# A change to a kernel

A Trainium2 kernel in raw Bass. Each change is traced through the code before it is run; then its result is given, and at the end why.

## The inputs

The reference program's inputs, by name, type and shape:

~~~text
L0_attn_x: float32 [1, 2048, 256]
L0_attn_Wqkv: float32 [256, 768]
L0_attn_Wlr: float32 [256, 12]
L0_attn_Wm: float32 [256, 4]
L0_attn_bm: float32 [4]
L0_attn_Ws: float32 [256, 4]
L0_attn_bs: float32 [4]
L0_attn_Wo: float32 [256, 256]
L0_attn_w0: float32 [4, 64, 64]
L0_attn_w1: float32 [4, 64, 64]
L0_attn_w2: float32 [4, 64, 64]
L0_attn_o_norm_g: float32 [64]
L0_attn_qk_scale: float32 [256, 2]
L0_attn_qk_offset: float32 [256, 2]
L0_ffn_gate_w: float32 [32, 256]
L0_ffn_gate_bias: float32 [32]
L0_ffn_fc1_w: float32 [128, 256]
L0_ffn_fc2_w: float32 [256, 128]
L0_ffn_w1: float32 [32, 128, 128]
L0_ffn_w2: float32 [32, 128, 128]
L0_ffn_shared_up_w: float32 [512, 256]
L0_ffn_shared_down_w: float32 [256, 512]
~~~

## The kernel

This version passes the check below. Parts that the changes do not touch are left out, as marked.

~~~python
import math
from contextlib import ExitStack
import concourse.bass as bass
from concourse import mybir
ALU = mybir.AluOpType
ACT = mybir.ActivationFunctionType
F32 = mybir.dt.float32
I32 = mybir.dt.int32
U32 = mybir.dt.uint32
AX_X = mybir.AxisListType.X
P = 128
D = 256
KT = D // P
HD = 64
NH = 4
G = 2
AHD = 128
NAH = D // AHD
# ... lines 19 to 38 left out
NS = [(4.0848, -6.8946, 2.927), (3.9505, -6.3029, 2.6377), (3.7418, -5.5913, 2.3037),
      (2.8769, -3.1427, 1.2046), (2.8366, -3.0525, 1.2012)]
NI = len(NS)
LR, MOM, SCL, GATE, SMALL = 0, 12, 16, 20, 52
class Expect:
    def __init__(self, eng, sem, name, first=1, step=1):
        self.eng, self.sem, self.step, self.due = eng, sem, step, first
    def wait(self, skip=0):
        self.eng.wait_ge(self.sem, self.due)
        self.due += self.step + skip
def tiles_of(n):
    return [0] if n == 0 else [t for t in (2 * n - 1, 2 * n) if t < 16]
def build(nc, x, wall_d, rows_d, wo, fast_d, affine_d, fc1T, fc2T, e1T, e2T, upT, downT, ident_d, fixed_d, out):
    T = x.shape[0]
    NT = T // P
    LAST = NT - 1
# ... lines 55 to 61 left out
    with ExitStack() as ctx:
# ... lines 63 to 66 left out
        def sem(name):
            return ctx.enter_context(nc.semaphore(name))
# ... lines 69 to 84 left out
        ident = sb("ident", [P, P])
# ... lines 86 to 88 left out
        affine = sb("affine", [P, NAH, 4])
# ... lines 90 to 102 left out
        X = [XX[g][:, :, :].rearrange("p b c -> p (b c)")[:, HD:4 * HD].rearrange("p (w c) -> p w c", w=3) for g in range(G)]
# ... lines 104 to 124 left out
        raw = sb("raw", [P, 3 * D])
        sig = sb("sig", [P, 3 * D])
        sl = sb("sl", [P, 3 * D])
        sq8 = sb("sq8", [P, 2 * D])
        r8 = sb("r8", [P, 4, 8])
        qkn = sb("qkn", [P, 2 * D])
# ... lines 131 to 138 left out
        qkT = sb("qkT", [P, 4, P])
# ... lines 140 to 143 left out
        to = sb("to", [P, D])
        tsq = sb("tsq", [P, D])
# ... lines 146 to 148 left out
        aqT = sb("aqT", [P, NAH, P])
        akT = sb("akT", [P, NAH, 2, P])
        vw = sb("vw", [P, 2, D])
        sm = sb("sm", [P, NAH, 2, P])
        pr = sb("pr", [P, NAH, 2, P])
        prT = sb("prT", [P, NAH, 2, P])
        r2 = sb("r2", [P, 4, 2])
        att = sb("att", [P, D])
# ... lines 157 to 169 left out
        before = sb("before", [P, P])
# ... lines 171 to 187 left out
        CC = [ctx.enter_context(nc.psum_tensor(f"CC{g}", [P, 1024], F32)) for g in range(G)]
        CA = [CC[g][:, 0:512] for g in range(G)]
        CB = [CC[g][:, 512:1024] for g in range(G)]
# ... lines 191 to 204 left out
        M0 = bank("M0")
        M1 = bank("M1")
        HB = bank("HB")
        YB = bank("YB")
        def per_group(name):
            return [sem(f"{name}{g}") for g in range(G)]
        e_ident = sem("ident_in")
        e_eye = sem("eye_ready")
        e_const, e_later, e_ffn_w, e_ttw, e_init = (sem(n) for n in (
            "first_const_in", "later_const_in", "ffn_weights_in", "fast_weights_in", "init"))
        e_x0, e_x1, e_x2 = sem("x_tile0_in"), sem("x_near_in"), sem("x_far_in")
        e_stored = [sem(f"stored{b}") for b in range(2)]
        e_stats, e_veps, e_rstd, e_shift, e_xn = (sem(n) for n in ("stats", "veps", "rstd", "shift", "xn_ready"))
        e_pt, e_xnT, e_pqa, e_pqb = (sem(n) for n in ("xn_turned", "xnT_ready", "qk_projected", "v_projected"))
        e_rawqk, e_rawv, e_z, e_sgs = (sem(n) for n in ("raw_qk", "raw_v", "z_ready", "sigmoids"))
        e_slqk, e_slv, e_sq8, e_ss8, e_n8, e_r8 = (sem(n) for n in ("silu_qk", "silu_v", "sq8", "ss8", "n8", "r8"))
        e_qkn, e_mm, e_mmc = (sem(n) for n in ("qkn_ready", "mom_summed", "mom_mean"))
        e_pnv, e_pnqk, e_vT, e_qkT = (sem(n) for n in ("v_turned", "qkn_turned", "vT_ready", "qkT_ready"))
        e_lt, e_ex, e_ln, e_lr, e_kl = (sem(n) for n in ("lr_steps", "lr_exp", "lr_ln", "lr_ready", "kl_ready"))
        e_k, e_kc, e_kd, e_ku, e_dgr = (per_group(n) for n in ("k_side", "k_copied", "k_steps", "k_u", "dgba"))
        e_dw, e_G, e_s3, e_ssb, e_sst, e_pw, e_x = (per_group(n) for n in ("dw", "G", "s3", "ssb", "sst", "pw", "X"))
# ... lines 226 to 228 left out
        e_qs, e_gsig, e_gt1, e_gh, e_qo, e_to = (sem(n) for n in ("q_side", "gate_sig", "gt1", "gh", "q_out", "to_copied"))
        e_msq, e_rms, e_tf, e_ttt = (sem(n) for n in ("ms", "rms", "ttt_steps", "ttt_ready"))
        e_at, e_aT, e_win, e_as, e_sm, e_nb, e_pr = (sem(n) for n in ("raw_turned", "aT", "window", "scores", "masked", "negmax", "probs"))
        e_ap, e_prT, e_av, e_at2, e_comb, e_ct, e_combT = (sem(n) for n in ("probs_turned", "prT", "att_pv", "att_steps", "comb", "comb_turned", "combT"))
        e_mask = sem("mask_ready")
        e_rt, e_gl, e_scores, e_pre = (sem(n) for n in ("route_steps", "logits", "gate_scores", "gate_products"))
        e_jrow = sem("jrow")
        e_zeroed, e_scat = sem("rows_zeroed"), sem("rows_scattered")
        e_tile, e_rows, e_gate = ([sem(f"{n}{b}") for b in range(RING)] for n in (
            "tile_weights_in", "tile_rows_in", "gate_rows"))
        e_xst, e_xsT, e_h, e_hs, e_hw, e_y, e_yo = (sem(n) for n in (
            "rows_turned", "xsT_ready", "h", "h_relu_sq", "h_weighted", "y", "y_copied"))
# ... lines 241 to 247 stand in the diff
        def turned(t):
            return 1 if t == 0 else 2 + (t - 1) // 2
        SLOTS = sorted([(s, "shared", q) for q, s in enumerate(SHARED)] + [(FIRST + n, "rows", n) for n in range(UNITS)])
# ... lines 251 to 272 left out
        def _(sp):
            xv = x.rearrange("(t p) d -> p t d", p=P)
            sp.dma_start(x_all[:, 0, :], x[0:P, :]).then_inc(e_x0, 16)
            sp.dma_start(ident[:, :], ident_d[:, :]).then_inc(e_ident, 16)
            for dst, src in ((wall[:, :, :], wall_d[:, :, :]),
                             (rows[:, :], rows_d.partition_broadcast(P))):
                sp.dma_start(dst, src).then_inc(e_const, 16)
            sp.dma_start(x_all[:, 1:5, :], xv[:, 1:5, :]).then_inc(e_x1, 16)
            for dst, src in ((fixed[:, :, :], fixed_d[:, :, :]), (affine[:, :, :], affine_d[:, :, :]),
                             (wo_s[:, :, :], wo.rearrange("(k p) n -> p k n", p=P))):
                sp.dma_start(dst, src).then_inc(e_later, 16)
# ... lines 284 to 332 left out
        def _(pool):
# ... lines 334 to 359 left out
            def prep_n8(m):
                pool.wait_ge(e_ss8, m + 1)
                power(r8[:, 1, :], r8[:, 0, :], half, 8).then_inc(e_n8, 1)
            def prep_kl(m):
# ... lines 364 to 366 left out
                kk = qkn[:, D:2 * D].rearrange("p (h c) -> p h c", c=HD)
                vv = sl[:, 2 * D:3 * D].rearrange("p (h c) -> p h c", c=HD)
                for dst, src, n in ((kl0, kk, 0), (kl2, kk, 2), (vl1, vv, 1)):
                    ins = pool.tensor_tensor(dst[:, :, :], src, lr[:, :, n:n + 1].to_broadcast([P, NH, HD]), ALU.mult)
                ins.then_inc(e_kl, 1)
            def window(m):
                pool.wait_ge(e_as, m)
                pool.wait_ge(e_av, m)
                pool.wait_ge(e_rawv, m + 1)
                pool.tensor_copy(akT[:, :, 0, :], akT[:, :, 1, :])
# ... lines 377 to 382 stand in the diff
                pool.tensor_copy(mask[:, 0, :], mask_prev[:, :]).then_inc(e_mask, 1)
            def k_u(i, g):
# ... lines 385 to 395 left out
            def body(i, last):
                if last:
# ... lines 398 to 403 left out
                move(i, "key side", 4)
                for g in range(G):
# ... lines 406 to 413 stand in the diff
                        fill[st] = fill.get(st, []) + [lambda n=n: prep_rstd(n)]
                for st in range(4 * NI):
                    for f in fill.get(st, []):
# ... lines 417 to 419 left out
                move(i, "row norm", 2 * NT if i == LAST - 1 else 3)
            def move(i, behind, count):
                order = ("key side", "momentum norm", "output norm", "key norm", "row norm")
                at = (i, order.index(behind))
# ... lines 424 to 430 stand in the diff
                row_pow(0, g)
            prep_n8(0)
# ... lines 433 to 437 left out
            for i in range(1, LAST):
                body(i, False)
            body(LAST, True)
        @block.scalar
        def _(act):
            for g in range(G):
                act.dma_start(Wn[g][:, :, :], fast_d[g]).then_inc(e_ttw, 16)
            for dst, src in ((gf_s[:, :, 0:P], fc1T.rearrange("(k p) n -> p k n", p=P)),
                             (gf_s[:, :, P:P + E], wall_d[:, :, 3 * D + GATE:3 * D + SMALL]),
                             (up_s[:, :, :], upT.rearrange("(k p) n -> p k n", p=P))):
                act.dma_start(dst, src).then_inc(e_ffn_w, 16)
            for dst, src in ((down_s[:, :, :], downT.rearrange("(k p) n -> p k n", p=P)), (fc2_s[:, :], fc2T)):
                act.dma_start(dst, src).then_inc(e_ffn_w, 16)
            def a(out_, in_, func, **kw):
                return nc.scalar.activation(out_, in_, func, **kw)
# ... lines 453 to 459 left out
            def ln_xnT(n):
                act.wait_ge(e_pt, n + 1)
                t = tiles_of(n)
                src = (M0 if n == 0 else HB)[:, 0:len(t) * D]
                a(xnT_all[:, t[0]:t[-1] + 1, :, :].rearrange("p n k c -> p (n k c)"), src, ACT.Copy).then_inc(e_xnT, 1)
            def gate_out(n):
# ... lines 466 to 469 left out
                a(lg[:, 2 * n:2 * n + 2, :], v[:, :, P:P + E], ACT.Copy).then_inc(e_gl, 1)
# ... lines 471 to 473 left out
            def prep_qk(m):
# ... lines 475 to 477 left out
                a(sig[:, 0:2 * D], M0[:, :], ACT.Sigmoid)
                a(raw[:, 0:2 * D], M0[:, :], ACT.Copy).then_inc(e_rawqk, 1)
            def prep_v(m):
                act.wait_ge(e_pqb, m + 1)
                act.wait_ge(e_win, 2 * m)
                a(sig[:, 2 * D:3 * D], M1[:, 0:D], ACT.Sigmoid)
                a(raw[:, 2 * D:3 * D], M1[:, 0:D], ACT.Copy).then_inc(e_rawv, 1)
            def prep_small(m):
                act.wait_ge(e_z, m + 1)
                act.wait_ge(e_ttt, m)
                a(sgs[:, :], z[:, MOM:GATE], ACT.Sigmoid).then_inc(e_sgs, 1)
            def prep_sq8(m):
                act.wait_ge(e_slqk, m + 1)
                a(sq8[:, :], sl[:, 0:2 * D], ACT.Square).then_inc(e_sq8, 1)
            def prep_vT(m):
                act.wait_ge(e_pnv, m + 1)
# ... lines 494 to 500 stand in the diff
            def lr_ln(m):
                act.wait_ge(e_lt, 3 * m + 2)
                a(lt[:, 3, :], lt[:, 2, :], ACT.Ln).then_inc(e_ln, 1)
            def k_side(i, g):
                act.wait_ge(e_k[g], i + 1)
                a(ks[g][:, 0, :], CB[g][:, 0:P], ACT.Sigmoid)
                a(ks[g][:, 1:3, :].rearrange("p w c -> p (w c)"), CB[g][:, P:3 * P], ACT.Copy).then_inc(e_kc[g], 1)
            def xt(i, g, it):
                act.wait_ge(e_t[g], i + 1)
                a(XT[g][:, :, :].rearrange("p w c -> p (w c)"), CA[g][:, 0:2 * P], ACT.Copy).then_inc(e_xt[g], 1)
            def ns_x(i, g, it):
                act.wait_ge(e_prod[g], 3 * NI * i + 3 * it + 3)
                if it < NI - 1:
                    a(XX[g][:, :, :], BOTH[g], ACT.Copy).then_inc(e_x[g], 1)
                else:
                    a(X[g][:, :, :], PROD[g], ACT.Copy).then_inc(e_x[g], 1)
            def w_T(m, g):
                act.wait_ge(e_wt[g], m + 1)
                for h in range(2):
                    c = slice(h * HD, (h + 1) * HD)
                    ins = a(WT[g][c, :, c], CA[g][0:HD, 0:3 * P].rearrange("p (w c) -> p w c", w=3)[:, :, c], ACT.Copy)
                ins.then_inc(e_WT[g], 1)
            def gate_sig(i):
                act.wait_ge(e_qs, i + 1)
                a(gsig[:, :, :], M0[:, :].rearrange("p (g w t) -> p g w t", g=G, w=2)[:, :, 0, :], ACT.Sigmoid)\
# ... lines 526 to 531 stand in the diff
                u, kind, n = h_unit(i, k)
                if u is None:
                    return
# ... lines 535 to 539 left out
                a(flat, HB[:, :], ACT.Relu).then_inc(e_hs, 1)
            def h_sq(i, k):
# ... lines 542 to 546 left out
                a(flat, flat, ACT.Square).then_inc(e_hs, 1)
            def y_side(i, k):
# ... lines 549 to 551 left out
                if kind == "rows" and n % HALVES == HALVES - 1:
# ... lines 553 to 556 left out
                    a(yo[done % 2][:, :], YB[:, 0:P], ACT.Copy).then_inc(e_yo, 1)
                if j is not None:
                    if j >= 2:
                        act.wait_ge(e_h, at_slot[FIRST + HALVES * (j - 1) - 1][0] + 1)
                    a(xsT[j % 2][:, :], YB[:, P:2 * P], ACT.Copy).then_inc(e_xsT, 1)
# ... lines 562 to 579 left out
            def probs(i):
                act.wait_ge(e_nb, i + 1)
                for h in range(NAH):
                    ins = a(pr[:, h].rearrange("p w k -> p (w k)"), sm[:, h].rearrange("p w k -> p (w k)"), ACT.Exp,
                            bias=r2[:, 1, h:h + 1], scale=ATT_SCALE, accum_out=r2[:, 2, h:h + 1])
# ... lines 585 to 591 stand in the diff
            def last_yT(n):
                act.wait_ge(e_yt, n + 1)
                a(yT[:, :, :].rearrange("p n c -> p (n c)"), HB[:, 0:2 * P], ACT.Copy).then_inc(e_yT, 1)
            def body(i, last):
                if last:
                    gate_sig(i)
# ... lines 598 to 605 stand in the diff
                    return
                m = i + 1
                k_side(i, 0)
# ... lines 609 to 614 left out
                def to_exp():
# ... lines 616 to 619 left out
                fill = {0: [lambda: h_slot(i, 1)], 1: [lambda: y_slot(i, 2)], 2: [lambda: q_out(i)], 3: [lambda: h_slot(i, 2)],
                        4: [lambda: prep_qk(m)], 6: [lambda: prep_v(m), lambda: h_first(i, 3)],
                        7: [lambda: prep_small(m), lambda: h_sq(i, 3), lambda: y_slot(i, 3)],
                        8: [lambda: prep_sq8(m)], 9: [lambda: prep_vT(m), lambda: y_slot(i, 4), to_exp],
                        10: [lambda: h_first(i, 4)], 11: [lambda: lr_exp(m), lambda: h_sq(i, 4)], 12: [lambda: prep_qkT(m)],
                        13: [lambda: probs(i), lambda: y_slot(i, 5)], 14: [lambda: h_first(i, 5)],
                        15: [lambda: lr_ln(m), lambda: probs_T(i)], 16: [lambda: h_sq(i, 5)], 17: [to_sigmoid]}
# ... lines 627 to 633 stand in the diff
                        for g in range(G):
                            xt(i, g, st // 4)
                    if st % 4 == 3:
                        for g in range(G):
                            ns_x(i, g, st // 4)
                    for f in fill.get(st, []):
# ... lines 640 to 644 left out
                if i == LAST - 1:
# ... lines 646 to 670 left out
        def _(pe):
            x_turn = [Expect(pe, e_x[g], f"x_turn{g}") for g in range(G)]
# ... lines 673 to 680 left out
            def mm(out_, lhsT, rhs, start=True, stop=True):
                return pe.matmul(out_, lhsT, rhs, start=start, stop=stop)
# ... lines 683 to 700 left out
            def prefixes():
# ... lines 702 to 705 left out
                mm(YB[:, NT * NG:2 * NT * NG], ones[:, :], chosen).then_inc(e_pre, 1)
            def prep_qk(m):
                pe.wait_ge(e_xnT, turned(m))
                pe.wait_ge(e_gh, m)
                mm(M0[:, :], xnT_all[:, m, 0, :], wall[:, 0, 0:2 * D], True, False)
            def prep_qk_more(m):
                for k in range(1, KT):
                    ins = mm(M0[:, :], xnT_all[:, m, k, :], wall[:, k, 0:2 * D], False, k == KT - 1)
                ins.then_inc(e_pqa, 1)
            def prep_v(m):
                pe.wait_ge(e_to, m)
                for k in range(KT):
                    ins = mm(M1[:, 0:D + GATE], xnT_all[:, m, k, :], wall[:, k, 2 * D:3 * D + GATE], k == 0, k == KT - 1)
                ins.then_inc(e_pqb, 1)
            def prep_mom(m):
                pe.wait_ge(e_sgs, m + 1)
                mm(M1[:, 0:NH], ones[:, :], sgs[:, 0:NH]).then_inc(e_mm, 1)
            def prep_turn_v(m):
                pe.wait_ge(e_slv, m + 1)
                pe.wait_ge(e_rawqk, m + 1)
                for g in range(G):
                    ins = pe.transpose(M0[:, g * P:(g + 1) * P], sl[:, 2 * D + g * P:2 * D + (g + 1) * P], ident[:, :])
# ... lines 728 to 735 stand in the diff
                pe.wait_ge(e_qkT, i + 1)
                pe.wait_ge(e_vT, i + 1)
                pe.wait_ge(e_WT[g], i + 1)
                mm(CB[g][:, 0:2 * P], qkT[:, 2 + g, :], WT[g][:, W0:W2 + 1, :].rearrange("p w c -> p (w c)"))
                pe.wait_ge(e_bd[g], i + 1)
                mm(CB[g][:, 2 * P:3 * P], vT[:, g, :], W1BD[g][:, :]).then_inc(e_k[g], 1)
            def grads(i, g):
                if g == 0:
                    kl_in.wait()
                d_in[g].wait()
                for h in range(2):
                    c = slice(h * HD, (h + 1) * HD)
                    mm(CA[g][c, 0:HD], dga[g][:, c], kl0[:, 2 * g + h, :])
                    mm(CA[g][c, HD:2 * HD], dhb[g][:, c], kl2[:, 2 * g + h, :])
                    ins = mm(CA[g][c, 2 * HD:3 * HD], vl1[:, 2 * g + h, :], hid[g][:, c])
                ins.then_inc(e_dw[g], 1)
            def sums(i, g):
                pe.wait_ge(e_s3[g], 2 * i + 2)
                mm(CB[g][:, 0:3], bdones[:, :], r3[g][:, 0, :]).then_inc(e_ssb[g], 1)
            def ns_turn(g):
                x_turn[g].wait()
# ... lines 757 to 759 left out
            def ns_gram(g, it):
                if it:
                    x_turn[g].wait(skip=1 if it == NI - 1 else 0)
# ... lines 763 to 765 left out
                else:
                    xt_in[g].wait()
# ... lines 768 to 772 left out
            def ns_square(g, it):
                am_in[g].wait()
# ... lines 775 to 778 left out
            def ns_apply(g, it):
                mp_in[g].wait()
# ... lines 781 to 783 left out
                else:
                    for what, w, c in PAIRS:
# ... lines 786 to 789 left out
                        else:
                            half = other(c) if w else c
                            ins = mm(CC[g][half, at:at + HD], X[g][c, w, :], Mp[g][c, w, :])
                ins.then_inc(e_prod[g], 1)
            def turn_w(m, g):
                if isinstance(m, int):
                    if m == 0:
                        pe.wait_ge(e_ttw, 16 * G)
                    else:
                        pe.wait_ge(e_wn[g], m)
                else:
                    wn_in[g].wait()
                for w in range(3):
                    ins = pe.transpose(CA[g][0:HD, w * P:(w + 1) * P], Wn[g][:, w, :], ident[:, :])
                ins.then_inc(e_wt[g], 1)
            def q_side(i):
# ... lines 806 to 808 left out
                pe.wait_ge(e_qkT, i + 1)
                for g in range(G):
                    for n, w in enumerate((W0, W2)):
                        ins = mm(M0[:, (2 * g + n) * P:(2 * g + n + 1) * P], WT[g][:, w, :], qkT[:, g, :])
# ... lines 813 to 858 stand in the diff
            def turn_rows(j, s):
                b = j % RING
# ... lines 861 to 863 left out
                pe.transpose(YB[:, P:2 * P], xs[b][:, 0:P], ident[:, :]).then_inc(e_xst, 1)
            def shared_up(q):
                for c in range(SC):
                    for k in range(KT):
                        ins = mm(HB[:, c * P:(c + 1) * P], up_s[:, k, c * P:(c + 1) * P], xnT_all[:, q, k, :], k == 0, k == KT - 1)
# ... lines 869 to 900 left out
            def y_slot(i, k):
# ... lines 902 to 904 left out
                elif kind == "rows":
# ... lines 906 to 911 left out
                    for e in range(EU):
                        first, final = n % HALVES == 0 and e == 0, n % HALVES == HALVES - 1 and e == EU - 1
                        ins = mm(YB[:, 0:P], hb[u % RING][:, e, :], e2_s[b][:, n % HALVES * EU + e, :], first, final)
# ... lines 915 to 925 left out
                    gate_rows(n)
            def last_turn(n):
# ... lines 928 to 933 stand in the diff
            def last_fc2(n):
                pe.wait_ge(e_yT, n + 1)
                pe.wait_ge(e_fin, n)
                pe.wait_ge(e_sd, len(SHARED))
                for l in range(2):
                    ins = mm(YB[:, l * D:(l + 1) * D], yT[:, l, :], fc2_s[:, :])
                ins.then_inc(e_f2, 1)
            def out_wo(i):
                pe.wait_ge(e_combT, i + 1)
                pe.wait_ge(e_comb, i + 1)
                for k in range(KT):
                    ins = mm(M0[:, 0:D], combT[:, k, :], wo_s[:, k, :], k == 0, k == KT - 1)
                ins.then_inc(e_out, 1)
# ... lines 947 to 964 stand in the diff
                k_side(i, 0)
                k_side(i, 1)
                q_side(i)
                att_turn(i)
# ... lines 969 to 977 left out
                fill = {2: [lambda: q_out(i)], 3: [lambda: h_slot(i, 2)],
                        5: [lambda: prep_v(m)], 6: [lambda: h_slot(i, 3)], 7: [lambda: y_slot(i, 3)],
                        9: [lambda: prep_mom(m), lambda: prep_turn_v(m), lambda: y_slot(i, 4)], 10: [lambda: h_slot(i, 4)],
                        11: [lambda: att_scores(i, False)], 12: [lambda: prep_turn_qk(m)],
                        13: [lambda: y_slot(i, 5)], 14: [lambda: h_slot(i, 5)],
                        15: [lambda: att_turn_p(i, False)], 17: [lambda: att_pv(i)]}
# ... lines 984 to 992 stand in the diff
                        if st % 4 == 0:
                            if st == 0:
# ... lines 995 to 1004 left out
                            ns_apply(g, st // 4)
                    for f in fill.get(st, []):
# ... lines 1007 to 1016 stand in the diff
                h_slot(i, 7)
                turn_w(m, 1)
            ln_turned(0)
            for g in range(G):
                turn_w(0, g)
# ... lines 1022 to 1027 left out
            prep_turn_qk(0)
# ... lines 1029 to 1031 left out
            for i in range(1, LAST):
                body(i, False)
            body(LAST, True)
        @block.vector
        def _(dve):
# ... lines 1037 to 1049 left out
            def heads(t, n):
                return t.rearrange("p (h c) -> p h c", h=n)
# ... lines 1052 to 1077 left out
            def prep_z(m):
                dve.wait_ge(e_rawv, m + 1)
                nc.vector.tensor_tensor(z[:, :], M1[:, D:D + GATE], bias[:, 0:GATE], ALU.add).then_inc(e_z, 1)
            def prep_silu_qk(m):
                dve.wait_ge(e_rawqk, m + 1)
                nc.vector.tensor_tensor(sl[:, 0:2 * D], raw[:, 0:2 * D], sig[:, 0:2 * D], ALU.mult).then_inc(e_slqk, 1)
            def prep_silu_v(m):
                dve.wait_ge(e_kl, m)
                dve.wait_ge(e_pnv, m)
                nc.vector.tensor_tensor(sl[:, 2 * D:3 * D], raw[:, 2 * D:3 * D], sig[:, 2 * D:3 * D], ALU.mult)\
                    .then_inc(e_slv, 1)
            def prep_ss8(m):
                dve.wait_ge(e_sq8, m + 1)
                nc.vector.tensor_reduce(r8[:, 0, :], heads(sq8[:, :], 8), AX_X, ALU.add).then_inc(e_ss8, 1)
            def prep_qkn(m):
                dve.wait_ge(e_n8, m + 1)
                nc.vector.tensor_scalar(r8[:, 2, :], r8[:, 1, :], 1e-5, None, ALU.add).then_inc(e_r8, 1)
                dve.wait_ge(e_r8, 2 * m + 1)
                nc.vector.reciprocal(r8[:, 3, :], r8[:, 2, :]).then_inc(e_r8, 1)
# ... lines 1097 to 1104 stand in the diff
                    c = slice(h * HD, (h + 1) * HD)
                    ins = nc.vector.tensor_scalar(mmc[c, :], M1[c, h:NH:2], 1.0 / P, None, ALU.mult)
                ins.then_inc(e_mmc, 1)
            def lr_a(m):
                dve.wait_ge(e_z, m + 1)
                nc.vector.scalar_tensor_tensor(lt[:, 0, :], z[:, LR:MOM], -1.0, z[:, LR:MOM], ALU.mult, ALU.min).then_inc(e_lt, 1)
            def lr_b(m):
# ... lines 1112 to 1117 left out
                nc.vector.tensor_tensor(lt[:, 6, :], lt[:, 1, :], lt[:, 4, :], ALU.subtract).then_inc(e_lr_steps, 1)
                dve.wait_ge(e_lr_steps, 3 * m + 1)
                nc.vector.tensor_tensor(lt[:, 6, :], lt[:, 6, :], lt[:, 5, :], ALU.mult).then_inc(e_lr_steps, 1)
            def lr_c(m):
                dve.wait_ge(e_ln, m + 1)
                nc.vector.scalar_tensor_tensor(lt[:, 7, :], z[:, LR:MOM], 0.0, lt[:, 3, :], ALU.max, ALU.add)\
                    .then_inc(e_lr_steps, 1)
                dve.wait_ge(e_lr_steps, 3 * m + 3)
# ... lines 1126 to 1128 left out
            def k_side(i):
                tt, stt = nc.vector.tensor_tensor, nc.vector.scalar_tensor_tensor
                sg, hbm, dhi = ([ks[g][:, n, :] for g in range(G)] for n in range(3))
                def silu(g):
                    dve.wait_ge(e_kc[g], i + 1)
                    tt(kt[g][:, 0, :], CB[g][:, 0:P], sg[g], ALU.mult).then_inc(e_kd[g], 1)
# ... lines 1135 to 1163 left out
            def sum_copy(i, g):
                dve.wait_ge(e_ssb[g], i + 1)
                nc.vector.tensor_copy(r3[g][:, 1, :], CB[g][:, 0:3]).then_inc(e_sst[g], 1)
            def x_first(i):
                for g in range(G):
# ... lines 1169 to 1173 left out
                    nc.vector.tensor_tensor(X[g][:, :, :], Mom[g][:, :, :],
                                            r3[g][:, 1, :].unsqueeze(2).to_broadcast([P, 3, HD]), ALU.mult).then_inc(e_x[g], 1)
            def ns_consts():
                dve.wait_ge(e_ident, 16)
                nc.vector.tensor_tensor(eye[:, :], ident[:, 0:HD], ident[:, HD:P], ALU.add).then_inc(e_eye, 1)
# ... lines 1179 to 1182 left out
            def ns_a(i, g, it):
                dve.wait_ge(e_prod[g], 3 * NI * i + 3 * it + 1)
                if i == 0 and it == 0:
                    dve.wait_ge(e_eye, 1 + NI)
                nc.vector.tensor_tensor(Am[g][:, :, :], PROD[g], shifts[:, it, :].unsqueeze(1).to_broadcast([P, 3, HD]), ALU.add)\
                    .then_inc(e_am[g], 1)
            def ns_m(i, g, it):
                dve.wait_ge(e_prod[g], 3 * NI * i + 3 * it + 2)
# ... lines 1191 to 1197 left out
            def update(i, g):
                dve.wait_ge(e_x[g], (NI + 1) * i + NI + 1)
# ... lines 1200 to 1202 left out
            def renorm(m):
                for g in range(G):
                    dve.wait_ge(e_pw[g], 2 * m + 1)
                    nc.vector.tensor_scalar(r3[g][:, 4, :], r3[g][:, 4, :], 1e-5, None, ALU.add).then_inc(e_up[g], 1)
                    dve.wait_ge(e_up[g], 5 * m + 2)
                    nc.vector.reciprocal(r3[g][:, 5, :], r3[g][:, 4, :]).then_inc(e_up[g], 1)
                    dve.wait_ge(e_up[g], 5 * m + 3)
                    nc.vector.tensor_tensor(r3[g][:, 5, :], r3[g][:, 5, :], nrm[g][:, :], ALU.mult).then_inc(e_up[g], 1)
                    dve.wait_ge(e_up[g], 5 * m + 4)
                    nc.vector.tensor_tensor(Wn[g][:, :, :], Wn[g][:, :, :],
                                            r3[g][:, 5, :].unsqueeze(2).to_broadcast([P, 3, HD]), ALU.mult).then_inc(e_wn[g], 1)
# ... lines 1214 to 1221 left out
            def q_gate(i):
                dve.wait_ge(e_gsig, i + 1)
                v = M0[:, :].rearrange("p (g w t) -> p g w t", g=G, w=2)
                nc.vector.tensor_tensor(gt1[:, :, :], v[:, :, 0, :], gsig[:, :, :], ALU.mult).then_inc(e_gt1, 1)
# ... lines 1226 to 1232 stand in the diff
            def q_norm(i):
                nc.vector.tensor_tensor(r4[:, 2, :], z[:, SCL:GATE], sgs[:, SCL - MOM:GATE - MOM], ALU.mult).then_inc(e_tf, 1)
                dve.wait_ge(e_tf, 3 * i + 1)
# ... lines 1236 to 1241 stand in the diff
                nc.vector.tensor_tensor(heads(ttt[:, :], NH), heads(tt1[:, :], NH),
                                        og_s[:, :].unsqueeze(1).to_broadcast([P, NH, HD]), ALU.mult).then_inc(e_ttt, 1)
            def att_scale(i):
                dve.wait_ge(e_at, i + 1)
                dve.wait_ge(e_win, 2 * i + 1)
# ... lines 1247 to 1260 stand in the diff
                dve.wait_ge(e_sm, i + 1)
                nc.vector.tensor_reduce(r2[:, 0, :], sm[:, :, :, :].rearrange("p h w k -> p h (w k)"), AX_X, ALU.max)\
                    .then_inc(e_nmx, 1)
                dve.wait_ge(e_nmx, i + 1)
                nc.vector.tensor_scalar(r2[:, 1, :], r2[:, 0, :], -ATT_SCALE, None, ALU.mult).then_inc(e_nb, 1)
            def att_out(i):
                nc.vector.wait_ge(e_pr, i + 1)
# ... lines 1268 to 1274 stand in the diff
                nc.vector.tensor_tensor(comb[:, :], att[:, :], ttt[:, :], ALU.add).then_inc(e_comb, 1)
            def route():
                tt, ts, stt = nc.vector.tensor_tensor, nc.vector.tensor_scalar, nc.vector.scalar_tensor_tensor
                def biased():
                    dve.wait_ge(e_scores, 1)
                    return tt(sbias[:, :, :], sc[:, :, :], gb[:, :].unsqueeze(1).to_broadcast([P, NT, E]), ALU.add)
# ... lines 1281 to 1289 left out
                def beaten():
                    for n in range(NG):
                        if n + 1 < NG:
                            ins = tt(beat[:, :, n, n + 1:NG], gs[:, :, n:n + 1].to_broadcast([P, NT, NG - 1 - n]),
# ... lines 1294 to 1335 left out
                def doubling(n):
                    def run():
                        by = 1 << n
                        src, dst = pre[n % 2], pre[1 - n % 2]
# ... lines 1340 to 1393 left out
                def after(step):
                    def run():
                        rt.wait()
# ... lines 1397 to 1423 left out
            def last_sum(n):
                if n % 2 == 0:
                    dve.wait_ge(e_gat[n // 2], 16 * 8)
                dve.wait_ge(e_yt, n)
                nc.vector.tensor_tensor(ys[:, :, :], xsrc[:, 2 * n:2 * n + 2, 0, 0:P], xsrc[:, 2 * n:2 * n + 2, 1, 0:P], ALU.add)\
                    .then_inc(e_ys, 1)
            def last_out(n):
                dve.wait_ge(e_f2, n + 1)
                dve.wait_ge(e_ot, min(2 * n + 2, NT))
                dve.wait_ge(e_sd, len(SHARED))
                if n >= 2:
                    dve.wait_ge(e_stored[n % 2], 16 * (n // 2))
                nc.vector.tensor_tensor(fin[n % 2][:, :, :], YB[:, :].rearrange("p (n c) -> p n c", n=2), x_all[:, 2 * n:2 * n + 2, :],
                                        ALU.add).then_inc(e_fin, 1)
            def total(i):
                dve.wait_ge(e_out, i + 1)
                dve.wait_ge(e_sd, shared_before(PER * i + PER - 2))
                nc.vector.tensor_tensor(x_all[:, i, :], M0[:, 0:D], x_all[:, i, :], ALU.add).then_inc(e_ot, 1)
# ... lines 1442 to 1455 stand in the diff
                    last_out(7)
                    return
                m = i + 1
# ... lines 1459 to 1468 left out
                fill = {0: [lambda: shared_add(i, 1), lambda: att_scale(i)], 2: [lambda: h_weight(i, 1), lambda: shared_add(i, 2)],
# ... lines 1470 to 1473 left out
                        10: [lambda: lr_a(m), lambda: prep_qkn(m), lambda: shared_add(i, 4)],
                        12: [lambda: att_mask(i)], 13: [lambda: att_max(i)],
# ... lines 1476 to 1484 stand in the diff
                        fill[st] = fill.get(st, []) + [lambda n=n: ln_stats(n)]
                    for n, st in ((5, 2), (6, 4), (7, 6), (8, 8)):
                        fill[st] = [lambda n=n: ln_shift(n)] + fill.get(st, [])
                for st in range(4 * NI):
                    for g in range(G):
                        if st % 4 in (1, 2):
                            (ns_a, ns_m)[st % 4 - 1](i, g, st // 4)
                        if st == 4 * NI - 1:
                            update(i, g)
                    for f in fill.get(st, []):
                        f()
                    if st % 4 != 1 and (i, st) > (SORT_STEP, 1):
                        for n in range(1 if i == SORT_STEP else 3 if st % 4 == 3 else 2):
# ... lines 1498 to 1513 stand in the diff
            ns_consts()
            dve.wait_ge(e_ttw, 16 * G)
# ... lines 1516 to 1530 left out
            prep_qkn(0)
# ... lines 1532 to 1549 left out
def kernel(**inputs):
# ... lines 1551 to 1561 left out
    affine = np.concatenate([a["attn_qk_scale"], a["attn_qk_offset"]], 1)
# ... lines 1563 to 1577 left out
~~~

## The check

Each version is built for the chip and then run in the instruction-level simulator with its race detector on. The run must end, and the outputs must be finite and agree with the reference within bounds. A version can fail by a data race, a semaphore race, a deadlock, NaN or inf, wrong values, a read of memory that it has not written, or a refusal by the build. The simulator fills memory that was never written with NaN and refuses most reads of bytes that still belong to an earlier tile. The race detector takes semaphore waits and drains, with what follows from them, as order. Queue order serves between TensorE's matmuls and transposes, except in the row-tile case below; on another engine it does not order a compute instruction's write after an earlier compute instruction's read, whatever the distance. It also counts as data races, when nothing orders them, two engines on one PSUM bank and 32-partition quadrant, reads included; two matmuls from different row tiles of one tiling mode into one bank and quadrant; and two Pool instructions in which different Q7 cores both read or both write the same 16 partitions, the cores being counted from each operand's start partition. A wait on an engine's compute instruction covers its earlier compute instructions. Most reads of SBUF or PSUM bytes last written under another tensor's name are refused, padding included.

## Change 1, to the kernel above

~~~diff
--- before.py
+++ after.py
@@ -241,7 +241,7 @@
         e_ysto = [sem(f"y_stored{b}") for b in range(2)]
         e_gat = [sem(f"y_gathered{t}") for t in range(4)]
         e_ys, e_yt, e_yT, e_f2, e_fin = (sem(n) for n in ("y_sum", "y_turned", "yT", "fc2_done", "fin_ready"))
-        e_lr_steps, e_nmx = sem("lr_sum_steps"), sem("max_ready")
+        e_lr_steps, e_nmx, e_tsq = sem("lr_sum_steps"), sem("max_ready"), sem("last_out_squared")
         e_sd = sem("shared_added")
         e_out, e_ot = (sem(n) for n in ("out_mm", "out_ready"))
         NCONST, NLATER, NFFN = 2, 3, 5
@@ -377,6 +377,15 @@
                 pool.tensor_copy(vw[:, 0, :], vw[:, 1, :]).then_inc(e_win, 1)
                 pool.wait_ge(e_win, 2 * m + 1)
                 pool.tensor_copy(vw[:, 1, :], raw[:, 2 * D:3 * D]).then_inc(e_win, 1)
+            def last_keys():
+                pool.wait_ge(e_as, LAST)
+                pool.tensor_copy(akT[:, :, 0, :], akT[:, :, 1, :]).then_inc(e_win, 1)
+            def last_values():
+                pool.wait_ge(e_av, LAST)
+                pool.wait_ge(e_rawv, LAST + 1)
+                pool.tensor_copy(vw[:, 0, :], vw[:, 1, :]).then_inc(e_win, 1)
+                pool.wait_ge(e_win, 2 * LAST + 2)
+                pool.tensor_copy(vw[:, 1, :], raw[:, 2 * D:3 * D]).then_inc(e_win, 1)
             def restore_mask():
                 pool.wait_ge(e_sm, 1)
                 pool.wait_ge(e_later, 16 * NLATER)
@@ -406,8 +415,10 @@
                     ss_pow(i, g)
                 move(i, "momentum norm", 5)
                 fill = {3: [lambda: rms_pow(i), lambda: move(i, "output norm", 6)],
-                        9: [lambda: prep_n8(m), lambda: move(i, "key norm", 6)],
+                        9: [lambda: prep_n8(m), lambda: move(i, "key norm", 8 if i == LAST - 1 else 6)],
                         16: [lambda: window(m)], 17: [lambda: prep_kl(m)]}
+                if i == LAST - 1:
+                    fill[13], fill[16], fill[17] = [last_keys], [last_values], []
                 if first:
                     fill[13] = [restore_mask]
                     for n, st in ((5, 1), (6, 4), (7, 6), (8, 8)):
@@ -424,7 +435,7 @@
                 for n in range(count):
                     if at >= SCATTER_AT and len(moved) > 2 * NT or at >= GATHER_AT and moved:
                         moved.pop(0)()
-            SCATTER_AT, GATHER_AT = (2, 4), (13, 4)
+            SCATTER_AT, GATHER_AT = (2, 4), (13, 3)
             moved = [lambda n=n: scatter(n) for n in range(2 * NT)] + [lambda n=n: gather(n) for n in range(2 * NT)]
             prep_rstd(0)
             for g in range(G):
@@ -494,7 +505,8 @@
                 a(vT[:, :, :].rearrange("p g t -> p (g t)"), M0[:, 0:D], ACT.Copy).then_inc(e_vT, 1)
             def prep_qkT(m):
                 act.wait_ge(e_pnqk, m + 1)
-                a(qkT[:, :, :].rearrange("p g t -> p (g t)"), M1[:, :], ACT.Copy).then_inc(e_qkT, 1)
+                n = 2 if m == LAST else 4
+                a(qkT[:, 0:n, :].rearrange("p g t -> p (g t)"), M1[:, 0:n * P], ACT.Copy).then_inc(e_qkT, 1)
             def lr_exp(m):
                 act.wait_ge(e_lt, 3 * m + 1)
                 a(lt[:, 1, :], lt[:, 0, :], ACT.Exp).then_inc(e_ex, 1)
@@ -526,6 +538,10 @@
                     .then_inc(e_gsig, 1)
             def q_out(i):
                 act.wait_ge(e_qo, i + 1)
+                if i == LAST:
+                    a(tsq[:, :], M1[:, 0:D], ACT.Square).then_inc(e_tsq, 1)
+                    a(to[:, :], M1[:, 0:D], ACT.Copy).then_inc(e_to, 1)
+                    return
                 a(to[:, :], M1[:, 0:D], ACT.Copy)
                 a(tsq[:, :], M1[:, 0:D], ACT.Square).then_inc(e_to, 1)
             def h_relu(i, k):
@@ -585,7 +601,8 @@
                 ins.then_inc(e_pr, 1)
             def probs_T(i):
                 act.wait_ge(e_ap, i + 1)
-                a(prT[:, :, :, :].rearrange("p h w k -> p (h w k)"), M1[:, :], ACT.Copy).then_inc(e_prT, 1)
+                src = CB[1] if i == LAST else M1[:, :]
+                a(prT[:, :, :, :].rearrange("p h w k -> p (h w k)"), src, ACT.Copy).then_inc(e_prT, 1)
             def comb_T(i):
                 act.wait_ge(e_ct, i + 1)
                 a(combT[:, :, :].rearrange("p h k -> p (h k)"), M1[:, 0:D], ACT.Copy).then_inc(e_combT, 1)
@@ -598,8 +615,8 @@
                     last_yT(5)
                     act.preload_act_table_set("natural_log_exp_and_others")
                     q_out(i)
+                    probs(i)
                     last_yT(6)
-                    probs(i)
                     probs_T(i)
                     last_yT(7)
                     comb_T(i)
@@ -627,7 +644,9 @@
                 if i == SORT_STEP:
                     fill[0].append(gate_scores)
                 if i == LAST - 1:
-                    for n, st in ((0, 4), (1, 8), (2, 12), (3, 16)):
+                    fill[9], fill[11] = [to_exp], []
+                    fill[15] = [lambda: probs_T(i)]
+                    for n, st in ((0, 4), (1, 8), (2, 11), (3, 16)):
                         fill[st] = fill.get(st, []) + [lambda n=n: last_yT(n)]
                 for st in range(4 * NI):
                     if st == 0:
@@ -728,8 +747,12 @@
                 ins.then_inc(e_pnv, 1)
             def prep_turn_qk(m):
                 pe.wait_ge(e_qkn, m + 1)
-                pe.wait_ge(e_mmc, m + 1)
-                for n in range(4):
+                if m == LAST:
+                    pe.wait_ge(e_rawv, m + 1)
+                    pe.wait_ge(e_z, m + 1)
+                else:
+                    pe.wait_ge(e_mmc, m + 1)
+                for n in range(2 if m == LAST else 4):
                     ins = pe.transpose(M1[:, n * P:(n + 1) * P], qkn[:, n * P:(n + 1) * P], ident[:, :])
                 ins.then_inc(e_pnqk, 1)
             def k_side(i, g):
@@ -813,46 +836,64 @@
                 ins.then_inc(e_qs, 1)
             def q_out(i):
                 pe.wait_ge(e_gh, i + 1)
-                pe.wait_ge(e_aT, i + 1)
+                if i == LAST:
+                    pe.wait_ge(e_combT, i)
+                else:
+                    pe.wait_ge(e_aT, i + 1)
                 for g in range(G):
                     ins = mm(M1[:, g * P:(g + 1) * P], gh[:, g, :], WT[g][:, W1, :])
                 ins.then_inc(e_qo, 1)
             def att_turn(i):
-                pe.wait_ge(e_combT, i)
+                if i == LAST:
+                    pe.wait_ge(e_yT, 3)
+                else:
+                    pe.wait_ge(e_combT, i)
                 pe.wait_ge(e_rawqk, i + 1)
                 for n in range(4):
-                    ins = pe.transpose(M1[:, n * P:(n + 1) * P], raw[:, n * P:(n + 1) * P], ident[:, :])
+                    ins = pe.transpose((HB if i == LAST else M1)[:, n * P:(n + 1) * P], raw[:, n * P:(n + 1) * P], ident[:, :])
                 ins.then_inc(e_at, 1)
             def att_scores(i, last):
                 pe.wait_ge(e_aT, i + 1)
-                pe.wait_ge(e_win, 2 * i + 2)
                 if last:
-                    pe.wait_ge(e_gh, i + 1)
+                    x_turn[0].wait()
                 else:
-                    pe.wait_ge(e_vT, i + 2)
+                    pe.wait_ge(e_win, 2 * i + 2)
+                    if i == LAST - 1:
+                        pe.wait_ge(e_rawqk, i + 2)
+                    else:
+                        pe.wait_ge(e_vT, i + 2)
+                dst = CB[0] if last else M0[:, :]
                 for h in range(NAH):
-                    ins = mm(M0[:, h * 2 * P:(h + 1) * 2 * P], aqT[:, h, :], akT[:, h].rearrange("p w k -> p (w k)"))
+                    ins = mm(dst[:, h * 2 * P:(h + 1) * 2 * P], aqT[:, h, :], akT[:, h].rearrange("p w k -> p (w k)"))
                 ins.then_inc(e_as, 1)
             def att_turn_p(i, last):
                 pe.wait_ge(e_pr, i + 1)
                 if last:
-                    pe.wait_ge(e_to, i + 1)
+                    x_turn[1].wait()
                 else:
                     pe.wait_ge(e_qkT, i + 2)
+                dst = CB[1] if last else M1[:, :]
                 for h in range(NAH):
                     for w in range(2):
                         n = 2 * h + w
-                        ins = pe.transpose(M1[:, n * P:(n + 1) * P], pr[:, h, w, :], ident[:, :])
+                        ins = pe.transpose(dst[:, n * P:(n + 1) * P], pr[:, h, w, :], ident[:, :])
                 ins.then_inc(e_ap, 1)
             def att_pv(i):
                 pe.wait_ge(e_prT, i + 1)
+                if i == LAST:
+                    pe.wait_ge(e_win, 2 * LAST + 3)
+                    pe.wait_ge(e_sm, LAST + 1)
+                dst = CB[0] if i == LAST else M0[:, :]
                 for h in range(NAH):
                     for w in range(2):
-                        ins = mm(M0[:, h * P:(h + 1) * P], prT[:, h, w, :], vw[:, w, h * P:(h + 1) * P], w == 0, w == 1)
+                        ins = mm(dst[:, h * P:(h + 1) * P], prT[:, h, w, :], vw[:, w, h * P:(h + 1) * P], w == 0, w == 1)
                 ins.then_inc(e_av, 1)
             def turn_comb(i):
                 pe.wait_ge(e_comb, i + 1)
-                pe.wait_ge(e_prT, i + 1)
+                if i == LAST:
+                    pe.wait_ge(e_to, i + 1)
+                else:
+                    pe.wait_ge(e_prT, i + 1)
                 for k in range(KT):
                     ins = pe.transpose(M1[:, k * P:(k + 1) * P], comb[:, k * P:(k + 1) * P], ident[:, :])
                 ins.then_inc(e_ct, 1)
@@ -928,6 +969,8 @@
                 pe.wait_ge(e_hs, 2 * len(SLOTS))
                 pe.wait_ge(e_ys, n + 1)
                 pe.wait_ge(e_yT, n)
+                if n == 3:
+                    pe.wait_ge(e_aT, LAST + 1)
                 for l in range(2):
                     ins = pe.transpose(HB[:, l * P:(l + 1) * P], ys[:, l, :], ident[:, :])
                 ins.then_inc(e_yt, 1)
@@ -947,18 +990,16 @@
             def body(i, last):
                 if last:
                     q_side(i)
-                    att_turn(i)
                     last_turn(5)
+                    last_fc2(5)
                     q_out(i)
-                    last_fc2(5)
-                    att_scores(i, True)
                     last_turn(6)
                     att_turn_p(i, True)
                     last_fc2(6)
                     att_pv(i)
                     last_turn(7)
+                    last_fc2(7)
                     turn_comb(i)
-                    last_fc2(7)
                     out_wo(i)
                     return
                 m = i + 1
@@ -984,9 +1025,10 @@
                 if i == SORT_STEP:
                     fill[14] = [prefixes] + fill[14]
                 if i == LAST - 1:
-                    for n, st in ((0, 3), (1, 7), (2, 11), (3, 15)):
+                    fill[9], fill[12] = [], [lambda: prep_turn_qk(m), lambda: att_turn(m)]
+                    for n, st in ((0, 3), (1, 7), (2, 10), (3, 15)):
                         fill[st] = fill.get(st, []) + [lambda n=n: last_turn(n)]
-                    for n, st in ((0, 6), (1, 10), (2, 14), (3, 18)):
+                    for n, st in ((0, 6), (1, 9), (2, 14), (3, 18)):
                         fill[st] = fill.get(st, []) + [lambda n=n: last_fc2(n)]
                 for st in range(4 * NI):
                     for g in range(G):
@@ -1007,10 +1049,15 @@
                         f()
                 y_slot(i, 6)
                 turn_comb(i)
+                if i == LAST - 1:
+                    att_scores(m, True)
+                    last_turn(4)
+                    out_wo(i)
+                    last_fc2(4)
+                    turn_w(m, 0)
+                    turn_w(m, 1)
+                    return
                 h_slot(i, 6)
-                if i == LAST - 1:
-                    last_turn(4)
-                    last_fc2(4)
                 out_wo(i)
                 y_slot(i, 7)
                 turn_w(m, 0)
@@ -1097,8 +1144,9 @@
                 dve.wait_ge(e_r8, 2 * m + 2)
                 dve.wait_ge(e_pnqk, m)
                 dve.wait_ge(e_kl, m)
-                nc.vector.tensor_tensor(heads(qkn[:, :], 8), heads(sl[:, 0:2 * D], 8),
-                                        r8[:, 3, :].unsqueeze(2).to_broadcast([P, 8, HD]), ALU.mult).then_inc(e_qkn, 1)
+                n = NH if m == LAST else 2 * NH
+                nc.vector.tensor_tensor(heads(qkn[:, 0:n * HD], n), heads(sl[:, 0:n * HD], n),
+                                        r8[:, 3, 0:n].unsqueeze(2).to_broadcast([P, n, HD]), ALU.mult).then_inc(e_qkn, 1)
             def prep_mean(m):
                 dve.wait_ge(e_mm, m + 1)
                 for h in range(2):
@@ -1226,7 +1274,10 @@
                 dve.wait_ge(e_gt1, i + 1)
                 nc.vector.tensor_tensor(gh[:, :, :], v[:, :, 1, :], gt1[:, :, :], ALU.mult).then_inc(e_gh, 1)
             def q_ms(i):
-                dve.wait_ge(e_to, i + 1)
+                if i == LAST:
+                    dve.wait_ge(e_tsq, 1)
+                else:
+                    dve.wait_ge(e_to, i + 1)
                 nc.vector.tensor_reduce(r4[:, 0, :], heads(tsq[:, :], NH), AX_X, ALU.add).then_inc(e_msq, 1)
                 dve.wait_ge(e_msq, 2 * i + 1)
                 nc.vector.tensor_scalar(r4[:, 0, :], r4[:, 0, :], 1.0 / HD, 1e-5, ALU.mult, ALU.add).then_inc(e_msq, 1)
@@ -1236,6 +1287,8 @@
                 dve.wait_ge(e_rms, i + 1)
                 nc.vector.tensor_tensor(r4[:, 3, :], r4[:, 2, :], r4[:, 1, :], ALU.mult).then_inc(e_tf, 1)
                 dve.wait_ge(e_tf, 3 * i + 2)
+                if i == LAST:
+                    dve.wait_ge(e_to, i + 1)
                 nc.vector.tensor_tensor(heads(tt1[:, :], NH), heads(to[:, :], NH),
                                         r4[:, 3, :].unsqueeze(2).to_broadcast([P, NH, HD]), ALU.mult).then_inc(e_tf, 1)
                 dve.wait_ge(e_tf, 3 * i + 3)
@@ -1247,14 +1300,15 @@
                 for c, dst in ((0, [aqT[:, h, :] for h in range(NAH)]), (1, [akT[:, h, 1, :] for h in range(NAH)])):
                     for h in range(NAH):
                         n = 2 * c + h
-                        ins = nc.vector.tensor_scalar(dst[h], M1[:, n * P:(n + 1) * P], affine[:, h, c:c + 1],
+                        ins = nc.vector.tensor_scalar(dst[h], (HB if i == LAST else M1)[:, n * P:(n + 1) * P], affine[:, h, c:c + 1],
                                                       affine[:, h, 2 + c:3 + c], ALU.mult, ALU.add)
                 ins.then_inc(e_aT, 1)
             def att_mask(i):
                 dve.wait_ge(e_as, i + 1)
                 if not (isinstance(i, int) and i == 0):
                     dve.wait_ge(e_mask, 1)
-                nc.vector.tensor_tensor(sm[:, :, :, :].rearrange("p h w k -> p h (w k)"), heads(M0[:, :], NAH),
+                src = CB[0] if i == LAST else M0[:, :]
+                nc.vector.tensor_tensor(sm[:, :, :, :].rearrange("p h w k -> p h (w k)"), heads(src, NAH),
                                         mask[:, :, :].rearrange("p w k -> p (w k)").unsqueeze(1)
                                         .to_broadcast([P, NAH, 2 * P]), ALU.add).then_inc(e_sm, 1)
             def att_max(i):
@@ -1268,7 +1322,8 @@
                 nc.vector.reciprocal(r2[:, 3, :], r2[:, 2, :]).then_inc(e_at2, 1)
                 dve.wait_ge(e_at2, 2 * i + 1)
                 dve.wait_ge(e_av, i + 1)
-                nc.vector.tensor_tensor(heads(att[:, :], NAH), heads(M0[:, 0:D], NAH),
+                src = CB[0] if i == LAST else M0[:, :]
+                nc.vector.tensor_tensor(heads(att[:, :], NAH), heads(src[:, 0:D], NAH),
                                         r2[:, 3, :].unsqueeze(2).to_broadcast([P, NAH, P]), ALU.mult).then_inc(e_at2, 1)
                 dve.wait_ge(e_at2, 2 * i + 2)
                 dve.wait_ge(e_ttt, i + 1)
@@ -1442,14 +1497,12 @@
             def body(i, last):
                 if last:
                     q_gate(i)
-                    att_scale(i)
+                    last_out(4)
                     last_sum(6)
                     q_ms(i)
                     last_out(5)
-                    att_mask(i)
-                    att_max(i)
+                    last_sum(7)
                     q_norm(i)
-                    last_sum(7)
                     last_out(6)
                     att_out(i)
                     total(i)
@@ -1476,9 +1529,11 @@
                         14: [lambda: lr_b(m), lambda: shared_add(i, 5)], 15: [lambda: h_weight(i, 4)], 16: [lambda: lr_c(m)], 17: [lambda: h_weight(i, 5)],
                         18: [lambda: att_out(i)]}
                 if i == LAST - 1:
-                    for n, st in ((0, 0), (1, 5), (2, 9), (3, 13)):
+                    fill[7], fill[9], fill[10] = [], [], [lambda: prep_qkn(m)]
+                    fill[14], fill[16] = [lambda: att_scale(m)], []
+                    for n, st in ((0, 0), (1, 4), (2, 8), (3, 13), (4, 16)):
                         fill[st] = fill.get(st, []) + [lambda n=n: last_sum(n)]
-                    for n, st in ((0, 8), (1, 12), (2, 16), (3, 18)):
+                    for n, st in ((0, 8), (1, 12), (2, 16)):
                         fill[st] = fill.get(st, []) + [lambda n=n: last_out(n)]
                 if i == 0:
                     for n, st in ((5, 0), (6, 2), (7, 4), (8, 6)):
@@ -1498,16 +1553,19 @@
                             if routing:
                                 routing.pop(0)()
                 if i == LAST - 1:
-                    last_sum(4)
+                    renorm(m)
+                    total(i)
+                    last_out(3)
+                    att_mask(m)
+                    att_max(m)
+                    last_sum(5)
+                    return
                 shared_add(i, 6)
                 renorm(m)
                 w_bd(m)
                 total(i)
                 shared_add(i, 7)
                 h_weight(i, 6)
-                if i == LAST - 1:
-                    last_out(4)
-                    last_sum(5)
             dve.wait_ge(e_init, 2)
             ln_stats(0)
             ln_first()
~~~

### Trace

1. The hunks, in order.
 - New semaphore e_tsq.
 - Pool: last_keys and last_values replace window at LAST-1 (fill 13 and 16). prep_kl is dropped there; the move count rises to 8; GATHER_AT becomes (13, 3).
 - Act: prep_qkT copies two blocks for LAST. q_out(LAST) squares first and increments e_tsq. probs_T reads CB[1]. probs moves before last_yT(6). to_exp moves to 9, fill 11 is emptied, probs_T is alone at 15, and last_yT(2) moves to 11.
 - PE: prep_turn_qk, q_out, att_turn (to HB), att_scores (CB[0]), att_turn_p (CB[1]), att_pv (CB[0]), turn_comb, last_turn(3), the last body, fills 9 and 12, and the tail of LAST-1.
 - DVE: prep_qkn halved, q_ms, q_norm, att_scale from HB, att_mask and att_out from CB[0], the last body, fills 7, 9, 10, 14 and 16, and the tail.

2. Pool window counts. A window(m) gives three e_win increments if the key copy carried one, but the printed waits are 2*m+1 inside window and 2*i+2 in scores. Before LAST, window(m) for m = 0..14 gives 2 each, 30 in all with T/P = 16, LAST = 15. last_keys gives 31, last_values 32 (its wait is 2*15+2 = 32, after its own vw[:,0] copy), then 33. att_pv(LAST) waits 2*15+3 = 33. att_scale(LAST) waits 2*15+1 = 31, which is last_keys. The counts fit.

3. Does last_keys overwrite keys in use? It waits e_as 15, the scores of tile 14, issued at PE fill 11. att_scale(15) writes akT[:,:,1] after e_win 31, and aqT after the same scores. At stage 13 Pool waits for e_as 15; PE issued it at 11. last_values waits e_av 15, which PE issues at stage 17 (att_pv(14)). Pool runs it at stage 16, as window did. Its r3/row_pow work has no printed dependence inside stages. The wait on e_rawv 16 is met by prep_v(15) on Act at stage 6, whose e_win wait is 2*15 = 30: met.

4. prep_v(15) on Act overwrites raw v after e_win 30, so window(14) is complete. raw[:,0:2D] is rewritten by prep_qk(15) on Act at 4; its left-out waits at 475 to 477 cover the earlier attention turn. With att_turn(15) now at stage 12, it waits e_rawqk 16. It reads raw and writes HB.

5. HB on PE at LAST-1. last_turn(2) sits at stage 10 and needs e_yT 2. att_turn(15) waits e_yT 3, which is Act last_yT(2) at stage 11 after PE's last_turn(2). fill for PE stage 10 already holds h_slot(i,4); with no slots at that step it presumably returns. PE stage 12 waits e_yT 3, supplied by Act stage 11. Act stage 11 is ns_x then last_yT(2). ns_x needs e_prod of stage 11 from PE, before 12. Fine.
 last_turn(3) at 15 overwrites HB[0:2P]; it waits e_aT 16. att_scale(15) is at DVE stage 14, waiting e_at 16 and e_win 31. DVE stage 14 precedes PE 15. last_yT(3) reads HB on Act at 16 after PE. DVE's read is finished by e_aT. The HB bank has no overlap.

6. Does DVE last_sum feed last_turn in time? last_sum(2) is at DVE 8 and waits e_yt 2 (last_turn(1), PE 7). last_turn(2) at PE 10 needs e_ys 3. last_sum(1) at DVE 4 waits e_yt 1 (PE 3). last_sum(3) at 13 waits e_yt 3 (PE 10). last_sum(4) at 16 waits e_yt 4 (PE 15) and e_gat[2]. The gathers come from Pool: e_gat[2] needs gathers 0..23 if ordered by tile. GATHER_AT opens at (13,3), key norm of step 13. Step 13 has key norm 6 and row norm 3. Step 14 = LAST-1 has key side 4, momentum 5, output 6, key norm 8: 6+3+4+5+6+8 = 32 = 2*NT. The row count in step 13 with the `2 * NT if i == LAST - 1 else 3` rule is 3. So every gather is issued by Pool stage 9 of step 14, before last_keys at 13. No Pool wait blocks e_gat.

7. Could the earlier gather opening read y before it is stored? The gather waits are left out (lines near 334 to 359); the yo stores depend on rows slots. SP stores carry e_ysto. The rows must be finished by step 13's stage 9. If a gather waited for a y store that PE produces after stage 9 of step 13, Pool would stall at prep_n8's fill end, and row norm pow of step 13 would wait, while PE goes on to its y_slot 6 and 7 after the loop. Between Pool stage 9 and the loop end Pool owes window at 16. PE att_scores at 11 needs e_win of the earlier window, and prep_kl is next-step work. PE's y_slot after the loop follows att_pv(i) at 17, which needs probs, not Pool window. turn_w(m) for the next tile waits renorm, after y_slot 6 and 7 on the queue. So even such a wait would mostly drain. The constants that SLOTS uses are left out, and last_turn(0) previously ran at step 14 stage 3, so rows are finished near then.

8. M1 and M0 at LAST-1. prep_turn_qk(15) drops e_mmc since prep_mom is removed; M1[0:2P] is overwritten after e_rawv 16 (Act reads) and e_z 16 (DVE read). e_sgs is not needed. Then att_turn_p(14) at 15 waits e_qkT 16: Act prep_qkT at 12. att_scores(14) writes M0 at PE 11; it waits e_rawqk 16, Act's copy after its Sigmoid of M0. Are vT and prep_turn_v gone? Act fill 9 is [to_exp] and no prep_vT. PE 9 is empty, and y_slot(i,4) is dropped with it.

9. Which fill functions vanish from DVE? The lines for 4 to 9 are left out, so whether 7 and 9 hold prep_silu_v and prep_mean cannot be read directly. Matching the removed e_slv, e_mm and e_mmc consumers, they fit. prep_qkn(15) still waits e_kl 15: prep_kl for m = 0..14 gives 15. e_pnqk 15 is also met. q_norm uses sgs and z, both kept by prep_small and prep_z. r8 power covers eight heads, harmlessly.

10. Act to_exp moved to 9 (lines 614 to 619 left out). Earlier it stood last at fill 9 and lr_exp at 11; lr_ln's entry is dropped at 15, and 17 keeps to_sigmoid. probs(14) at 13 uses Exp after it. The removed h_first and h_sq entries at 11 are idle if slots are over. lr_a and lr_b at DVE 10 and 14 drop together.

11. The tail. PE: turn_comb(14) waits e_prT 15. att_scores(15) waits e_aT 16 and x_turn[0]. x_turn counts: Expect starts at 1, with NI+1 = 6 e_x increments per step. ns_turn waits the first, and ns_gram it = 1..4 wait once each, with skip 1 on the last. Per step: waits at 6i+1 (ns_turn, it = 0), and 6i+2..6i+5, if ns_turn(g) is called only at st 0; then skip makes due 6i+7. At the end of step 14 due is 6*14+7 = 91, while e_x would reach only 90 at step 14's end if steps begin at 0.

12. Correction to that reading: whether ns_turn is called at every iteration. If it waited on x for each transpose, as `x_turn[g].wait()` with the skip in ns_gram suggests, the counting must be redone. Increments per step are x_first 1 and ns_x 5 = 6; update waits (NI+1)*i+NI+1 = 6i+6. PE waits: ns_turn once per step with `if st == 0`, and ns_gram for it = 1..4, total 5 plus skip 1 = 6. The skip is applied after the wait at it = 4 (value 6i+5), which makes due 6i+7. So at LAST, x_turn[0].wait() asks for 6*15+1 = 91. The unseen lines 757 to 789 cannot change this: the next step's ns_turn must wait for x_first at 6(i+1)+1, so 15 steps leave due at 91.

13. Who could supply the 91st increment? e_x[g] is raised by DVE x_first, once a step, and by Act ns_x, five a step. update's wait `(NI + 1) * i + NI + 1` confirms six per step. Steps 0..14 run them, 90 in all. The last bodies of DVE and Act call neither x_first nor ns_x. DVE after the loop runs renorm, total, last_out(3) and att_mask(15); att_mask waits e_as 16, which is this very att_scores. PE is stuck before last_turn(4), out_wo(14) and turn_w(15). DVE total(14) waits e_out 15, which stands behind it on PE. Nobody can proceed.

14. Remaining places. att_turn_p(LAST) has the same kind of wait on x_turn[1], also 91. q_out(LAST) writing M1 after e_combT 15, and q_norm waiting e_to 16, both order properly. att_pv waits e_sm 16 before reusing CB[0]. turn_comb waits e_to 16 before writing M1. These close.

15. Weighing: attention operands, HB reuse and window counts hold. The wait on x_turn[0] asks e_x0 for 91 when only 90 increments exist; it is certain on every schedule. The forecast is a hang at the end of step LAST-1, with PE on e_x and DVE on e_out.

Verdict before the run: it deadlocks (chance of passing: 12 in 100).

### Result

The version deadlocked.

~~~text
DeadlockException: Deadlock detected!
simulate(): machine quiescent with 27 timeline(s) still parked — deadlock:
  core 0 I-10345: parked on SemWait { wait: SyncWait { sync_type: semaphore, id: 165, ant_name: Some("X0"), wait_mode: sem_ge_imm, wait_value: Some(91), wait_reg: None }, receive_overhead_ns: 29 }
  core 0 I-14046: parked on SemWait { wait: SyncWait { sync_type: semaphore, id: 252, ant_name: Some("out_mm"), wait_mode: sem_ge_imm, wait_value: Some(15), wait_reg: None }, receive_overhead_ns: 11 }
  core 0 I-1565: parked on SemWait { wait: SyncWait { sync_type: semaphore, id: 195, ant_name: Some("ms"), wait_mode: sem_ge_imm, wait_value: Some(32), wait_reg: None }, receive_overhead_ns: 35 }
  core 0 I-3399: parked on SemWait { wait: SyncWait { sync_type: semaphore, id: 244, ant_name: Some("y_turned"), wait_mode: sem_ge_imm, wait_value: Some(5), wait_reg: None }, receive_overhead_ns: 8 }
[cut]
~~~

## Trying a fix

Step 13 found it: `X0` is parked for 91, and `out_mm` for 15 stands behind it. A repair can ask for `(NI + 1) * LAST` = 90, the final `ns_x` read of the bank; `x_turn[1].wait()` can be given the same on `e_x[1]`.

~~~diff
--- before.py
+++ after.py
@@ -856,5 +856,5 @@
                 pe.wait_ge(e_aT, i + 1)
                 if last:
-                    x_turn[0].wait()
+                    pe.wait_ge(e_x[0], (NI + 1) * LAST)
                 else:
                     pe.wait_ge(e_win, 2 * i + 2)
@@ -870,5 +870,5 @@
                 pe.wait_ge(e_pr, i + 1)
                 if last:
-                    x_turn[1].wait()
+                    pe.wait_ge(e_x[1], (NI + 1) * LAST)
                 else:
                     pe.wait_ge(e_qkT, i + 2)
~~~

Fifteen steps raise each `e_x[g]` to 90, and the last increment follows the Scalar engine's read of `PROD[g]`, so both waits end and still guard `CB[0]` and `CB[1]`. The printed order of `last_turn`, `last_fc2`, `last_sum` and `last_out` closes in the last body. The remaining risk is a race or a missing count in left-out lines that the hang hid, such as the waits of `q_side` or the earlier gathers. A pass is the likelier outcome. Chance of passing: 80 in 100.

The patched version passed the check.

The run confirms that with both waits at 90 the kernel ends, race-free and with values in bounds; no chip ran it. The patch cures the fault: it waits for increments that exist, gives up nothing of the change and adds no order beyond the final `ns_x`. The `x_turn[1]` line was not tested alone. That the bank read by `ns_x` is the one overwritten rests on left-out definitions of `PROD`. No further printed place needs mending.

## Why change 1 failed

The rule that decides the case: a wait for at least a count ends only if that many increments can come without whatever stands behind the wait. `Expect` with its `skip` sets the due value for the next step's `x_first`, and the last tile has none. The rule comes from the code's arithmetic. Before the change, the last tile's scores and turned probabilities went to `M0` and `M1`, behind `e_gh` and `e_to`, and used no `x_turn`. The Trainium skill's page on debugging hangs lists unsatisfiable semaphore waits as a cause, so a chip would hang too.

The trace in hindsight. Steps 11 to 13 decided it and hold. The message confirms the due value and that `e_x[0]` did not reach it; the 90 comes from the code, and the patched version's wait at 90 was met. These details of the trace are false. Steps 1 and 10 say that `to_exp` moves to fill 9; it already stood last there, and the change only leaves it alone. Step 10 also speaks of a removed `h_first` at 11; `h_first(i, 4)` is at 10 and stays, while fill 11 loses `lr_exp(m)` and `h_sq(i, 4)`. Step 8 says that TensorE's fill 9 is empty, but after `fill[9]` is cleared the loop with `(1, 9)` puts `last_fc2(1)` there. Step 15 writes `e_x0`, which is the semaphore of the first x load; the one meant is `e_x[0]`. Step 14 named the same fault on `x_turn[1]`, a wait that TensorE did not reach in the failing run. Steps 7, 9 and 10 rested partly on left-out lines and inference. The pass of the patched version shows in the simulator that the gather timing of step 7, the dropped fills of step 9, and the HB reuse and window counts of steps 2 to 5 cause no failure of the check. It settles nothing about a chip.

To carry over. When a change reuses a running wait counter, above all one that skips ahead for the next round, compute its due value at the new wait and compare it with the increments that can come without anything that stands behind that wait.
